# A change to a kernel

A Trainium2 kernel in raw Bass. Each change is traced through the code before it is run; then its result is given, and at the end why.

## The inputs

From the reference program:

~~~python
kernel_name = 'mk_seq_preln_d1_jaxref_r8_93c2b7'
_drawn_inputs = setup_inputs
def setup_inputs(seed: int=0):
    np.random.seed(seed)
    _w = jnp.asarray
    def _L0_attn_setup():
        import jax, jax.numpy as jnp
        import numpy as np
        B, T, D = (2, 256, 128)
        H, DH = (16, 64)
        BASE = 10000.0
        def _rotate_half(u):
            u1, u2 = (u[..., :u.shape[-1] // 2], u[..., u.shape[-1] // 2:])
            return jnp.concatenate((-u2, u1), axis=-1)
        def _rope_cos_sin(seq_len, dim, dtype):
            inv_freq = 1.0 / BASE ** (jnp.arange(0, dim, 2, dtype=jnp.float32) / dim)
            t = jnp.arange(seq_len, dtype=jnp.float32)
            freqs = jnp.einsum('i,j->ij', t, inv_freq)
            emb = jnp.concatenate((freqs, freqs), axis=-1)
            return (emb.astype(dtype), jnp.cos(emb).astype(dtype), jnp.sin(emb).astype(dtype))
        key = jax.random.key(seed)
        k1, k2, k3 = jax.random.split(key, 3)
        x = jax.random.normal(k1, (B, T, D), dtype=jnp.float32)
        qkv_w = jax.random.normal(k2, (3 * H * DH, D), dtype=jnp.float32) * np.sqrt(2.0 / (3 * H * DH))
        out_w = jax.random.normal(k3, (D, H * DH), dtype=jnp.float32) * np.sqrt(2.0 / D)
        return {'x': x, 'qkv_w': qkv_w, 'out_w': out_w}
    _L0_attn_in = _L0_attn_setup()
    def _L0_ffn_setup():
        import jax, jax.numpy as jnp
        import numpy as np
        CAPACITY_FACTOR = 1.25
        key = jax.random.key(seed)
        ks = jax.random.split(key, 6)
        B, S, H, E = (4, 512, 128, 8)
        scale = 1.0 / np.sqrt(H)
        return {'tokens': jax.random.normal(ks[0], (B, S, H), dtype=jnp.float32), 'gate_w': jax.random.normal(ks[1], (E, H), dtype=jnp.float32) * scale, 'w1': jax.random.normal(ks[2], (E, H, H), dtype=jnp.float32) * scale, 'b1': jax.random.normal(ks[3], (E, H), dtype=jnp.float32) * 0.01, 'w2': jax.random.normal(ks[4], (E, H, H), dtype=jnp.float32) * scale, 'b2': jax.random.normal(ks[5], (E, H), dtype=jnp.float32) * 0.01}
    _L0_ffn_in = _L0_ffn_setup()
    _d = {'L0_attn_x': _L0_attn_in['x'], 'L0_attn_qkv_w': _L0_attn_in['qkv_w'], 'L0_attn_out_w': _L0_attn_in['out_w'], 'L0_ffn_gate_w': _L0_ffn_in['gate_w'], 'L0_ffn_w1': _L0_ffn_in['w1'], 'L0_ffn_b1': _L0_ffn_in['b1'], 'L0_ffn_w2': _L0_ffn_in['w2'], 'L0_ffn_b2': _L0_ffn_in['b2']}
    _x0 = _d['L0_attn_x']
    _d['L0_attn_x'] = jax.random.normal(jax.random.fold_in(jax.random.key(seed), 1), (2, 1024, 128), dtype=_x0.dtype)
    del _x0
    return _d
def setup_inputs(seed=0):
    import zlib
    import numpy as np
    out = dict(_drawn_inputs(seed))
    spreads = {}
    factors = {}
    for name, (base, spread) in spreads.items():
        noise = np.random.default_rng([zlib.crc32(name.encode()), seed]).standard_normal(out[name].shape)
        drawn = base * np.exp(spread * noise) if base else spread * noise
        out[name] = jnp.asarray(drawn.astype(out[name].dtype))
    for name, factor in factors.items():
        out[name] = (out[name] * factor).astype(out[name].dtype)
    return out
~~~

## The kernel

This version passes the check below. Parts that the changes do not touch are left out, as marked.

~~~python
from contextlib import ExitStack
import concourse.bass as bass
from concourse import mybir
F32 = mybir.dt.float32
F32R = mybir.dt.float32r
BF16 = mybir.dt.bfloat16
I32 = mybir.dt.int32
ALU = mybir.AluOpType
ACT = mybir.ActivationFunctionType
AX = mybir.AxisListType
P = 128
MASKED = -3.0e38
EPS = 1e-5
UNITS = [(0, 0), (0, 1), (1, 0), (1, 1)]
KT = [4, 8, 4, 8]
T_OF = [0, 4, 12, 16]
T_STEP = 24
LAG = 3
S_STEP = 16
X_STEP = 8
J_STEP = 8
def step_order():
    events = [(u, ki) for u in range(4) for ki in range(KT[u])]
    extra = {
        (0, 0): [("J", 0)], (0, 1): [("J", 1)], (0, 2): [("J", 2)], (0, 3): [("Y", 1, 3), ("J", 3)],
        (1, 0): [("J", 4)], (1, 1): [("J", 5)], (1, 2): [("J", 6)], (1, 3): [("J", 7)],
        (1, 4): [("Y", 0, 0)], (1, 6): [("X", 0)], (1, 7): [("X", 1)],
        (2, 3): [("Y", 0, 1)],
        (3, 0): [("X", 2)], (3, 1): [("X", 3)], (3, 2): [("X", 4)], (3, 3): [("Y", 0, 2)],
        (3, 4): [("X", 5)], (3, 5): [("X", 6)], (3, 6): [("X", 7)],
    }
    order = []
    for n, (u, ki) in enumerate(events):
        order.append(("T", u, ki))
        order.append(("PV", 1 if n < LAG else 0, *events[n - LAG]))
        ahead = 1 if u == 3 else 0
        if UNITS[u][1] == 1:
            if ki < 4:
                order.append(("S", ahead, (u + 1) % 4, ki))
            if ki == 7:
                order.append(("S", ahead, (u + 2) % 4, 0))
        elif ki < 3:
            order.append(("S", 0, u + 1, ki + 1))
        order += extra.get((u, ki), [])
    return order
def exp_later(order):
    out = []
    held = [("S", 0, 1, 0)]
    for item in order:
        if item[0] == "S" and item[3] < 3:
            held.append(item)
            continue
        out.append(item)
        if item[0] == "T":
            out += held
            held = []
    return out
ORDER = step_order()
ACT_ORDER = exp_later(ORDER)
SHARED = [i for i in ORDER if i[0] in ("J", "X", "Y")]
def attention_moe_kernel(nc, x, qkv_wT, out_wT, gate_wT, w1T, b1T, w2T, b2, cos, sin, ident_in, mask_in, lower_in, out):
    N, D = x.shape
    TILES = N // P
    B = 2
    QT = TILES // B
    E = gate_wT.shape[1]
    CAP = int(1.25 * N / E)
    PAIRS = qkv_wT.shape[1] // 384
    HEADS = 2 * PAIRS
    STEPS = 2 * PAIRS
    x_v = x.rearrange("(t p) d -> p t d", p=P)
    out_v = out.rearrange("(t p) d -> p t d", p=P)
    with ExitStack() as ctx:
        def sb(name, shape, dt=F32):
            return ctx.enter_context(nc.sbuf_tensor(name, shape, dt))
        def ps(name, shape, dt=F32):
            return ctx.enter_context(nc.psum_tensor(name, shape, dt))
        def sem(name):
            return ctx.enter_context(nc.semaphore(name))
# ... lines 80 to 85 left out
        ident = sb("ident", [P, P])
        mask_f = sb("mask_f", [P, P])
        mask = sb("mask", [P, P], BF16)
        ident_b = sb("ident_b", [P, P], BF16)
# ... lines 90 to 98 left out
        xnT = sb("xnT", [P, N])
        qkv = sb("qkv", [P, QT, 384])
# ... lines 101 to 104 left out
        k_hi = sb("k_hi", [P, 2, 2, 1024], F32R)
        k_lo = sb("k_lo", [P, 2, 2, 1024], F32R)
# ... lines 107 to 112 left out
        pt_lo1 = sb("pt_lo1", [P, 3456], F32R)
        neg_max = sb("neg_max", [P, S_STEP])
        row_sum = sb("row_sum", [P, 4, 4])
        inv_sum = sb("inv_sum", [P, 4, 4])
        o_t = sb("o_t", [P, 2, 512])
        xn = roped[:, 0:4, :, :, :].rearrange("p t a b d -> p (t a) (b d)")
        s_ps = ps("s_ps", [P, 2, 1024])
        pt_ps = ps("pt_ps", [P, 2, 512])
        o_ps = ps("o_ps", [P, 512])
        m_ps = ps("m_ps", [P, 512])
        load_x = sem("load_x")
        load_c = sem("load_c")
        load_w = sem("load_w")
# ... lines 126 to 132 left out
        proj_done = sem("proj_done")
        qkv_ready = sem("qkv_ready")
# ... lines 135 to 137 left out
        qk_hi_ready = sem("qk_hi_ready")
        qk_ready = sem("qk_ready")
# ... lines 140 to 143 left out
        probs_ready = sem("probs_ready")
        pt_ready = sem("pt_ready")
        pt_hi_ready = sem("pt_hi_ready")
        pt_split = sem("pt_split")
# ... lines 148 to 151 left out
        y_added = sem("y_added")
# ... lines 153 to 192 left out
        def p_off(c, j):
            return sum((4 * c + i + 1) * P for i in range(j))
        def pt_cols(c, ki):
            start = 0
            for k in range(ki + 1):
                first = max(0, k - 4 * c)
                pad = 1 if first == 3 else 0
                width = (4 - first + pad) * P
                if k == ki:
                    return start, width, (first - pad) * P, pad * P
                start += width
        probs = [p0, p1]
        pt_hi = [pt_hi0, pt_hi1]
        pt_lo = [pt_lo0, pt_lo1]
        block = ctx.enter_context(nc.Block())
        def at(per_step, p, b, i):
            return p * (2 * per_step) + (b * per_step + i)
        def run(eng, step):
            for b in range(B):
                step(0, b, b == 0, False)
            with eng.Fori(1, PAIRS - 1) as p:
                for b in range(B):
                    step(p, b, False, False)
            for b in range(B):
                step(PAIRS - 1, b, False, b == 1)
        def skipped(item, first, last):
            back = item[0] in ("PV", "Y") and item[1] == 1
            ahead = item[0] in ("J", "X") or (item[0] == "S" and item[1] == 1)
            return (first and back) or (last and ahead)
        @block.sync
        def _(sp):
            sp.dma_start(y[:, 0:QT, :], x_v[:, 0:QT, :]).then_inc(load_x, 16)
            sp.dma_start(y[:, QT:TILES, :], x_v[:, QT:TILES, :]).then_inc(load_x, 16)
            sp.dma_start(ident[:, :], ident_in).then_inc(load_c, 16)
            sp.dma_start(w_qkv[:, :], qkv_wT).then_inc(load_w, 16)
            sp.dma_start(cos_s[:, :, :], cos).then_inc(load_c, 16)
# ... lines 229 to 233 left out
            sp.dma_start(w_gate[:, :], gate_wT).then_inc(load_o, 16)
            sp.wait_ge(y_added, 4 * STEPS)
            sp.dma_start(out_v, y[:, :, :]).then_inc(stored, 16)
            sp.wait_ge(stored, 16)
# ... lines 238 to 240 left out
                def load_expert(e):
                    sp.dma_start(w1_s, w1T[bass.ds(e, 1)].rearrange("a h f -> (a h) f")).then_inc(fw_load, 16)
                    sp.dma_start(w2_s, w2T[bass.ds(e, 1)].rearrange("a f g -> (a f) g")).then_inc(fw_load, 16)
                    sp.dma_start(b1c, b1T[bass.ds(e, 1)].rearrange("a f o -> (a f) o")).then_inc(fw_load, 16)
                    sp.dma_start(b2r, b2[bass.ds(e, 1)]).then_inc(fw_load, 16)
# ... lines 246 to 254 left out
        def _(pool):
            def rope(p, b, first):
                for hf in range(2):
                    t0 = 4 * hf
                    src = qkv[:, t0:t0 + 4, 0:256].rearrange("p t (s d) -> p t s d", d=64)
                    by_cos = rope_cos[:, :, :].rearrange("p t (s d) -> p t s d", d=64)
                    by_sin = rope_sin[:, :, :].rearrange("p t (s d) -> p t s d", d=64)
                    def table(tab, lo, n):
                        return tab[:, t0:t0 + 4, lo:lo + n].unsqueeze(2).to_broadcast([P, 4, 4, n])
                    def twice(a):
                        return a[:, :, :].rearrange("p t (s d) -> p (t s) d", d=64).unsqueeze(2).to_broadcast([P, 16, 2, 64])
                    pool.wait_ge(qkv_ready, at(J_STEP, p, b, 4 * hf + 4))
                    if first and hf == 0:
                        pool.wait_ge(load_c, 16 * 5)
                    else:
                        pool.wait_ge(rope_ready, at(2, p, b, hf))
                    pool.tensor_tensor(by_cos, src, table(cos_s, 0, 64), ALU.mult).then_inc(rope_part, 1)
                    pool.tensor_tensor(by_sin[:, :, :, 0:32], src[:, :, :, 32:64], table(sin_s, 0, 32),
                                       ALU.mult).then_inc(rope_part, 1)
# ... lines 274 to 278 left out
                    else:
                        pool.wait_ge(turned, at(X_STEP, p, b - 1, 6 + 2 * hf))
                    dst = roped[:, t0:t0 + 4, :, :, :].rearrange("p t s a d -> p (t s) a d")
                    pool.tensor_tensor(dst, twice(rope_cos), twice(rope_sin), ALU.add).then_inc(rope_ready, 1)
            def values(p, b, reused):
                v = qkv[:, :, 256:384].rearrange("p t (h d) -> p t h d", d=64)
                if reused:
                    pool.wait_ge(pv_done, at(4, p, b - 2, 4))
                dst = v_st[:, b, :, :, :]
                pool.tensor_tensor(dst[:, :, :, 0:64], v, ones[:, 0:1].unsqueeze(2).unsqueeze(3).to_broadcast(
                    [P, QT, 2, 64]), ALU.mult).then_inc(v_hi_ready, 1)
                pool.wait_ge(v_hi_ready, at(1, p, b, 1))
                pool.tensor_tensor(dst[:, :, :, 64:128], v, dst[:, :, :, 0:64], ALU.subtract).then_inc(v_ready, 1)
            pool.wait_ge(const_ready, 7)
            for b in range(B):
# ... lines 294 to 300 left out
        def _(act):
            def deviation(n):
                act.wait_ge(ln_step, n)
                nc.scalar.activation(sd[:, :], ve[:, :], ACT.Sqrt).then_inc(sd_ready, 1)
            def xn_copy(n0):
                for g in range(4):
                    act.wait_ge(xn_turned, n0 + g + 1)
                    nc.scalar.activation(xnT[:, 512 * g:512 * g + 512], pt_ps[:, g % 2, :],
                                         ACT.Copy).then_inc(xnT_ready, 1)
            def project(p, b, t, first):
                if t == 0 and not first:
                    act.wait_ge(rope_ready, at(2, p, b, 0))
                    act.wait_ge(v_ready, at(1, p, b, 0))
                act.wait_ge(proj_done, at(J_STEP, p, b, t + 1))
                nc.scalar.activation(qkv[:, t, :], m_ps[:, 0:384], ACT.Copy).then_inc(qkv_ready, 1)
            def high(p, b, xi, reused):
                h, hf, k = xi // 4, xi // 2 % 2, xi % 2
                if xi == 0 and reused:
                    act.wait_ge(scores_ready, at(S_STEP, p, b - 1, 0))
                act.wait_ge(turned, at(X_STEP, p, b, xi + 1))
                dst = (k_hi if k else q_st)[:, b % 2, h, 512 * hf:512 * hf + 512]
                nc.scalar.activation(dst, m_ps[:, :], ACT.Copy, scale=1.0 if k else 0.125).then_inc(qk_hi_ready, 1)
            def exps(p, b, u, j, early):
                c = UNITS[u][1]
                w = (4 * c + j + 1) * P
                if j == 0 and not early:
                    act.wait_ge(pt_ready, at(T_STEP, p, b, [-8, 0, 4, 12][u]))
                act.wait_ge(max_ready, at(S_STEP, p, b, 4 * u + j + 1))
                o = p_off(c, j)
                nc.scalar.activation(probs[c][:, o:o + w], s_ps[:, j % 2, 0:w], ACT.Exp,
                                     bias=neg_max[:, 4 * u + j:4 * u + j + 1],
                                     accum_out=row_sum[:, u, j:j + 1]).then_inc(probs_ready, 1)
            def step(p, b, first, last):
                start = first or (isinstance(p, int) and p == 0)
                pend = []
                for item in ACT_ORDER:
                    if skipped(item, first, last):
                        continue
                    if item[0] == "T":
                        _, u, ki = item
                        c = UNITS[u][1]
                        if ki == 0 and not (first and u < 2):
                            act.wait_ge(pv_done, at(4, p, b, u - 1))
                        act.wait_ge(pt_ready, at(T_STEP, p, b, T_OF[u] + ki + 1))
                        o, w, _, pad = pt_cols(c, ki)
                        nc.scalar.activation(pt_hi[c][:, o + pad:o + w], pt_ps[:, ki % 2, 0:w - pad],
                                             ACT.Copy).then_inc(pt_hi_ready, 1)
                    elif item[0] == "PV":
                        _, d, u, ki = item
                        if ki == KT[u] - 1:
                            if not (first and d == 0 and u < 2):
                                act.wait_ge(y_done, at(4, p, b - d, u - 1))
                            act.wait_ge(pv_done, at(4, p, b - d, u + 1))
                            nc.scalar.activation(o_t[:, u % 2, :], o_ps[:, :], ACT.Copy).then_inc(o_ready, 1)
                    elif item[0] == "S":
                        _, d, u, j = item
                        exps(p, b + d, u, j, first and d == 0 and u < 2)
                    elif item[0] == "J":
                        project(p, b + 1, item[1], False)
                    elif item[0] == "X":
                        high(p, b + 1, item[1], not first)
# ... lines 362 to 369 left out
            run(act, step)
            act.wait_ge(y_done, 4 * STEPS - 2)
            act.wait_ge(pv_done, 4 * STEPS)
            nc.scalar.activation(o_t[:, 1, :], o_ps[:, :], ACT.Copy).then_inc(o_ready, 1)
            deviation(2)
            xn_copy(4)
            act.wait_ge(gate_shift, 1)
            nc.scalar.activation(ex, lg, ACT.Exp).then_inc(gate_exp, 1)
            act.wait_ge(flag_ready, 1)
            kept = act.value_load(flag[0:1, 0:1], min_val=0, max_val=1)
            with act.If(kept):
                with act.Fori(0, E) as e:
                    act.wait_ge(fw_load, e * 64 + 64)
                    for g in range(4):
                        act.wait_ge(f_h, e * 4 + (g + 1))
                        nc.scalar.activation(z_s, o_ps[:, :], ACT.Identity, bias=b1c).then_inc(f_z, 1)
                        act.wait_ge(f_z, e * 4 + (g + 1))
                        nc.scalar.activation(e_s, z_s, ACT.Exp, scale=-1.0).then_inc(f_e, 1)
            act.nop()
        @block.vector
        def _(dve):
            def layernorm(k):
                for t in range(TILES):
                    nc.vector.bn_stats(stats[:, t, :], y[:, t, :]).then_inc(gate_step, 1)
                dve.wait_ge(gate_step, link[0] + TILES)
                for t in range(TILES):
                    nc.vector.bn_aggr(mean_var[:, t, :], stats[:, t, :]).then_inc(gate_step, 1)
                dve.wait_ge(gate_step, link[0] + 2 * TILES)
                link[0] += 2 * TILES
                nc.vector.tensor_scalar(ve[:, :], mean_var[:, :, 1], EPS, None, ALU.add).then_inc(ln_step, 1)
                dve.wait_ge(sd_ready, k)
                after(nc.vector.reciprocal(r0[:, :], sd[:, :]))
                after(nc.vector.tensor_tensor(r1[:, :], r0[:, :], r0[:, :], ALU.mult))
                after(nc.vector.tensor_tensor(r1[:, :], r1[:, :], ve[:, :], ALU.mult))
                after(nc.vector.tensor_scalar(r1[:, :], r1[:, :], -0.5, 1.5, ALU.mult, ALU.add))
                after(nc.vector.tensor_tensor(rstd[:, :], r0[:, :], r1[:, :], ALU.mult))
                for t in range(TILES):
                    ins = nc.vector.tensor_scalar(xn[:, t, :], y[:, t, :], mean_var[:, t, 0:1], rstd[:, t:t + 1],
                                                  ALU.subtract, ALU.mult)
                    ins.then_inc(xn_ready, 1)
            link = [0]
            def after(ins):
                ins.then_inc(gate_step, 1)
                link[0] += 1
                dve.wait_ge(gate_step, link[0])
            def low(p, b, xi):
                h, hf, k = xi // 4, xi // 2 % 2, xi % 2
                cols = slice(512 * hf, 512 * hf + 512)
                dve.wait_ge(qk_hi_ready, at(X_STEP, p, b, xi + 1))
                if k:
                    nc.vector.tensor_tensor(k_lo[:, b % 2, h, cols], m_ps[:, :], k_hi[:, b % 2, h, cols],
                                            ALU.subtract).then_inc(qk_ready, 1)
                else:
                    q = q_st[64:128, b % 2, h, cols]
                    nc.vector.scalar_tensor_tensor(out=q, in0=m_ps[64:128, :], scalar=0.125, in1=q,
                                                   op0=ALU.mult, op1=ALU.subtract).then_inc(qk_ready, 1)
            def maxes(p, b, u, j):
                w = (4 * UNITS[u][1] + j + 1) * P
                dve.wait_ge(scores_ready, at(S_STEP, p, b, 4 * u + j + 1))
                nc.vector.tensor_reduce(neg_max[:, 4 * u + j:4 * u + j + 1], s_ps[:, j % 2, 0:w], AX.X, ALU.max,
                                        negate=True).then_inc(max_ready, 1)
            def add_y(p, b, u):
                c = UNITS[u][1]
                dve.wait_ge(probs_ready, at(S_STEP, p, b, 4 * u + 4))
                nc.vector.reciprocal(inv_sum[:, u, :], row_sum[:, u, :]).then_inc(inv_ready, 1)
                dve.wait_ge(inv_ready, at(4, p, b, u + 1))
                dve.wait_ge(y_done, at(4, p, b, u + 1))
                for j in range(4):
                    rows = y[:, QT * (b % 2) + 4 * c + j, :]
                    ins = nc.vector.scalar_tensor_tensor(out=rows, in0=m_ps[:, j * P:(j + 1) * P],
                                                         scalar=inv_sum[:, u, j:j + 1], in1=rows,
                                                         op0=ALU.mult, op1=ALU.add)
                ins.then_inc(y_added, 1)
            def step(p, b, first, last):
                for item in ORDER:
                    if skipped(item, first, last):
                        continue
                    if item[0] == "T":
                        _, u, ki = item
                        c = UNITS[u][1]
                        o, w, _, pad = pt_cols(c, ki)
                        dve.wait_ge(pt_hi_ready, at(T_STEP, p, b, T_OF[u] + ki + 1))
                        nc.vector.tensor_tensor(pt_lo[c][:, o + pad:o + w], pt_ps[:, ki % 2, 0:w - pad],
                                                pt_hi[c][:, o + pad:o + w], ALU.subtract).then_inc(pt_split, 1)
                    elif item[0] == "S":
                        maxes(p, b + item[1], item[2], item[3])
                    elif item[0] == "Y":
                        if not (first and item[1] == 0 and item[2] == 0):
                            dve.wait_ge(y_added, at(4, p, b - item[1], item[2]))
                        add_y(p, b - item[1], item[2])
                    elif item[0] == "X":
                        low(p, b + 1, item[1])
            nc.vector.memset(ones[:, :], 1.0).then_inc(const_ready, 1)
# ... lines 463 to 465 left out
            dve.wait_ge(load_c, 16 * 5)
            nc.vector.tensor_copy(mask[:, :], mask_f[:, :]).then_inc(const_ready, 1)
            nc.vector.tensor_copy(ident_b[:, :], ident[:, :]).then_inc(const_ready, 1)
            dve.wait_ge(load_x, 32)
            layernorm(1)
            for xi in range(X_STEP):
                low(0, 0, xi)
            for j in range(4):
                maxes(0, 0, 0, j)
            maxes(0, 0, 1, 0)
            run(dve, step)
            dve.wait_ge(y_added, 4 * STEPS - 1)
            add_y(PAIRS - 1, 1, 3)
            dve.wait_ge(y_added, 4 * STEPS)
            layernorm(2)
            dve.wait_ge(gate_done, 1)
            logits = m_ps[:, 0:TILES * E].rearrange("p (t e) -> p t e", e=E)
            wide = [P, TILES, E]
            after(nc.vector.tensor_reduce(g_max, logits, AX.X, ALU.max))
            nc.vector.tensor_tensor(lg, logits, g_max.unsqueeze(2).to_broadcast(wide), ALU.subtract).then_inc(gate_shift, 1)
            dve.wait_ge(gate_exp, 1)
            after(nc.vector.tensor_reduce(g_sum, ex, AX.X, ALU.add))
# ... lines 488 to 490 left out
            own = pr.unsqueeze(3).to_broadcast([P, TILES, E, E])
            nc.vector.tensor_tensor(gt, other, own, ALU.is_gt).then_inc(gate_step, 1)
            link[0] += 1
            after(nc.vector.tensor_tensor(eq, other, own, ALU.is_equal))
# ... lines 495 to 497 left out
            after(nc.vector.tensor_scalar(sel, sel, 2.0, None, ALU.is_lt))
            nc.vector.tensor_reduce(cnt, sel.rearrange("p t e -> p e t"), AX.X, ALU.add).then_inc(count_part, 1)
            dve.wait_ge(count_done, 1)
            after(nc.vector.tensor_scalar(keep, m_ps[:, 256:256 + E], float(CAP), None, ALU.is_le))
# ... lines 502 to 505 left out
            with dve.If(kept):
                after(nc.vector.tensor_tensor(sel, sel, keep.unsqueeze(1).to_broadcast(wide), ALU.mult))
                after(nc.vector.tensor_tensor(wt, pr, sel, ALU.mult))
                with dve.Fori(0, E) as e:
                    nc.vector.tensor_copy(we.unsqueeze(2), wt[:, :, bass.ds(e, 1)]).then_inc(f_we, 1)
                    for g in range(4):
                        dve.wait_ge(f_e, e * 4 + (g + 1))
                        nc.vector.tensor_scalar(e_s, e_s, 1.0, None, ALU.add).then_inc(f_step, 1)
                        dve.wait_ge(f_step, e * 8 + (2 * g + 1))
                        nc.vector.reciprocal(e_s, e_s).then_inc(f_step, 1)
# ... lines 516 to 519 left out
                        for j in range(4):
                            rows = y[:, 4 * g + j, :]
                            ins = nc.vector.scalar_tensor_tensor(out=rows, in0=m_ps[:, j * P:(j + 1) * P],
                                                                 scalar=we[:, 4 * g + j:4 * g + j + 1], in1=rows,
                                                                 op0=ALU.mult, op1=ALU.add)
                        ins.then_inc(f_add, 1)
                        dve.wait_ge(f_add, e * 4 + (g + 1))
            dve.nop()
        @block.tensor
        def _(pe):
            def turn_xn(n0):
                for g in range(4):
                    pe.wait_ge(xn_ready, n0 + 4 * g + 4)
                    if g >= 2:
                        pe.wait_ge(xnT_ready, n0 // 4 + g - 1)
                    for t in range(4):
                        mm = nc.tensor.transpose(pt_ps[:, g % 2, t * P:(t + 1) * P], xn[:, 4 * g + t, :], ident[:, :])
                    mm.then_inc(xn_turned, 1)
            def shared_free(p, b, item):
                if item[0] == "J":
                    pe.wait_ge(qkv_ready, at(J_STEP, p, b, item[1] + 1))
                elif item[0] == "X":
                    pe.wait_ge(qk_ready, at(X_STEP, p, b, item[1] + 1))
                else:
                    pe.wait_ge(y_added, at(4, p, b, item[2] + 1))
            def project(p, b, t):
                w = w_qkv[:, bass.ds(p * 384, 384)] if b < 2 else w_qkv[:, bass.ds(p * 384 + 384, 384)]
                col = (QT * (b % 2) + t) * P
                nc.tensor.matmul(m_ps[:, 0:384], xnT[:, col:col + P], w, start=True, stop=True).then_inc(proj_done, 1)
            def turn(p, b, xi):
                h, hf, k = xi // 4, xi // 2 % 2, xi % 2
                pe.wait_ge(rope_ready, at(2, p, b, hf + 1))
                for t in range(4):
                    src = roped[:, 4 * hf + t, 2 * k + h, :, :].rearrange("p a d -> p (a d)")
                    mm = nc.tensor.transpose(m_ps[:, t * P:(t + 1) * P], src, ident[:, :])
                mm.then_inc(turned, 1)
            def scores(p, b, u, j, early):
                h, c = UNITS[u]
                qt = 4 * c + j
                width = (qt + 2) // 2 * 2 * P
                if not early:
                    pe.wait_ge(probs_ready, at(S_STEP, p, b, 4 * u + j - 1))
                if j == 0:
                    pe.wait_ge(qk_ready, at(X_STEP, p, b, [2, 4, 6, 8][u]))
                q = q_st[:, b % 2, h, qt * P:(qt + 1) * P]
                for lo in range(0, width, 512):
                    hi = min(lo + 512, width)
                    diag = lo <= qt * P < hi
                    o = s_ps[:, j % 2, lo:hi]
                    nc.tensor.matmul(o, q, k_hi[:, b % 2, h, lo:hi], start=True, stop=False)
                    mm = nc.tensor.matmul(o, q, k_lo[:, b % 2, h, lo:hi], start=False, stop=not diag)
                mm = nc.tensor.matmul(s_ps[:, j % 2, qt * P:(qt + 1) * P], ident_b[:, :], mask[:, :],
                                      start=False, stop=True)
                mm.then_inc(scores_ready, 1)
            def values(p, b, u, ki):
                h, c = UNITS[u]
                pe.wait_ge(pt_split, at(T_STEP, p, b, T_OF[u] + ki + 1))
                o, w, first_col, _ = pt_cols(c, ki)
                v = v_st[:, b % 2, ki, h, :]
                last = ki == KT[u] - 1
                nc.tensor.matmul(o_ps[:, first_col:512], v, pt_hi[c][:, o:o + w], start=(ki == 0), stop=False)
                mm = nc.tensor.matmul(o_ps[:, first_col:512], v, pt_lo[c][:, o:o + w], start=False, stop=last)
                if last:
                    mm.then_inc(pv_done, 1)
            def output(p, b, u):
                h = UNITS[u][0]
                pe.wait_ge(o_ready, at(4, p, b, u + 1))
                head = p * 2 + h if b >= 0 else p * 2 + (h - 2)
                w = w_out[:, bass.ds(head, 1), :].rearrange("p a d -> p (a d)")
                for j in range(4):
                    mm = nc.tensor.matmul(m_ps[:, j * P:(j + 1) * P], o_t[:, u % 2, j * P:(j + 1) * P], w,
                                          start=True, stop=True)
                mm.then_inc(y_done, 1)
            def step(p, b, first, last):
                before = (b, ("X", X_STEP - 1))
                for item in ORDER:
                    if skipped(item, first, last):
                        continue
                    if item[0] in ("J", "X", "Y"):
                        shared_free(p, *before)
                    if item[0] == "T":
                        _, u, ki = item
                        c = UNITS[u][1]
                        if ki == 0:
                            pe.wait_ge(probs_ready, at(S_STEP, p, b, 4 * u + 4))
                        if not (first and u == 0 and ki < 2):
                            pe.wait_ge(pt_split, at(T_STEP, p, b, T_OF[u] + ki - 1))
                        j0 = max(0, ki - 4 * c)
                        for j in range(j0, 4):
                            o = p_off(c, j) + ki * P
                            mm = nc.tensor.transpose(pt_ps[:, ki % 2, (j - j0) * P:(j - j0 + 1) * P],
                                                     probs[c][:, o:o + P], ident[:, :])
                        mm.then_inc(pt_ready, 1)
                    elif item[0] == "PV":
                        _, d, u, ki = item
                        if ki == 0:
                            if not (first and u == 0):
                                pe.wait_ge(o_ready, at(4, p, b, u))
                            if u == 0:
                                pe.wait_ge(v_ready, at(1, p, b, 1))
                        values(p, b - d, u, ki)
                    elif item[0] == "S":
                        scores(p, b + item[1], item[2], item[3], False)
                    elif item[0] == "J":
                        project(p, b + 1, item[1])
                        before = (b + 1, item)
                    elif item[0] == "X":
                        turn(p, b + 1, item[1])
                        before = (b + 1, item)
                    elif item[0] == "Y":
                        output(p, b - item[1], item[2])
                        before = (b - item[1], item)
            pe.wait_ge(load_c, 16 * 5)
            turn_xn(0)
            pe.wait_ge(xnT_ready, 4)
            pe.wait_ge(load_w, 16)
            pe.wait_ge(load_o, 48)
            pe.wait_ge(const_ready, 7)
            for t in range(QT):
                if t:
                    shared_free(0, 0, ("J", t - 1))
                project(0, 0, t)
            shared_free(0, 0, ("J", QT - 1))
            for xi in range(X_STEP):
                if xi:
                    shared_free(0, 0, ("X", xi - 1))
                turn(0, 0, xi)
            for j in range(4):
                scores(0, 0, 0, j, j < 2)
            scores(0, 0, 1, 0, False)
            run(pe, step)
            for ki in range(8 - LAG, 8):
                values(PAIRS - 1, 1, 3, ki)
            pe.wait_ge(y_added, 4 * STEPS - 1)
            output(PAIRS - 1, 1, 3)
            turn_xn(TILES)
            pe.wait_ge(y_added, 4 * STEPS)
            pe.wait_ge(xnT_ready, 8)
            for t in range(TILES):
                mm = nc.tensor.matmul(m_ps[:, t * E:(t + 1) * E], xnT[:, t * P:(t + 1) * P], w_gate[:, :],
                                      start=True, stop=True)
            mm.then_inc(gate_done, 1)
            pe.wait_ge(count_part, 1)
            nc.tensor.matmul(m_ps[:, 256:256 + E], ones[:, :], cnt, start=True, stop=True).then_inc(count_done, 1)
            pe.wait_ge(flag_ready, 1)
            kept = pe.value_load(flag[0:1, 0:1], min_val=0, max_val=1)
            with pe.If(kept):
                with pe.Fori(0, E) as e:
                    pe.wait_ge(fw_load, e * 64 + 64)
                    for g in range(4):
                        nc.tensor.matmul(o_ps[:, :], w1_s, xnT[:, 512 * g:512 * g + 512],
                                         start=True, stop=True).then_inc(f_h, 1)
                        pe.wait_ge(f_act, e * 4 + (g + 1))
                        for j in range(4):
                            o = m_ps[:, j * P:(j + 1) * P]
                            nc.tensor.matmul(o, hs[:, j * P:(j + 1) * P], w2_s, start=True, stop=False)
                            mm = nc.tensor.matmul(o, ones[0:1, :], b2r, start=False, stop=True)
                        mm.then_inc(f_y, 1)
                        pe.wait_ge(f_add, e * 4 + (g + 1))
            pe.nop()
def kernel(L0_attn_x, L0_attn_qkv_w, L0_attn_out_w, L0_ffn_gate_w, L0_ffn_w1, L0_ffn_b1, L0_ffn_w2, L0_ffn_b2):
# ... lines 681 to 684 left out
    nb, T, D = L0_attn_x.shape
    N = nb * T
    E = L0_ffn_gate_w.shape[0]
    HD = L0_attn_out_w.shape[1]
    DH = 64
# ... lines 690 to 712 left out
    args = [nc.dram_tensor(f"in_{k}", a.shape, mybir.dt.from_np(a.dtype), kind="ExternalInput").ap()
            for k, a in arrays.items()]
    out = nc.dram_tensor("out_y", (N, D), F32, kind="ExternalOutput").ap()
# ... lines 716 to 719 left out
~~~

## The check

Each version is built for the chip and then run in the instruction-level simulator with its race detector on. The run must end, and the outputs must be finite and agree with the reference within bounds. A version can fail by a data race, a semaphore race, a deadlock, NaN or inf, wrong values, a read of memory that it has not written, or a refusal by the build. The simulator fills memory that was never written with NaN and refuses most reads of bytes that still belong to an earlier tile.

## Change 1, to the kernel above

~~~diff
--- before.py
+++ after.py
@@ -57,7 +57,19 @@
     return out
 ORDER = step_order()
 ACT_ORDER = exp_later(ORDER)
-SHARED = [i for i in ORDER if i[0] in ("J", "X", "Y")]
+RING = 3
+SHARED = [i for i in ORDER if i[0] in ("T", "J", "X", "Y")]
+BANK = {item: n % RING for n, item in enumerate(SHARED)}
+def bank_before(item, first):
+    n, back = SHARED.index(item), 0
+    while True:
+        n -= 1
+        if n < 0:
+            if first:
+                return None
+            n, back = len(SHARED) - 1, 1
+        if BANK[SHARED[n]] == BANK[item] and not (first and SHARED[n][0] == "Y" and SHARED[n][1] == 1):
+            return SHARED[n], back
 def attention_moe_kernel(nc, x, qkv_wT, out_wT, gate_wT, w1T, b1T, w2T, b2, cos, sin, ident_in, mask_in, lower_in, out):
     N, D = x.shape
     TILES = N // P
@@ -117,9 +129,9 @@
         o_t = sb("o_t", [P, 2, 512])
         xn = roped[:, 0:4, :, :, :].rearrange("p t a b d -> p (t a) (b d)")
         s_ps = ps("s_ps", [P, 2, 1024])
-        pt_ps = ps("pt_ps", [P, 2, 512])
         o_ps = ps("o_ps", [P, 512])
-        m_ps = ps("m_ps", [P, 512])
+        ring_ps = ps("ring_ps", [P, RING, 512])
+        m_ps = ring_ps[:, 0, :]
         load_x = sem("load_x")
         load_c = sem("load_c")
         load_w = sem("load_w")
@@ -205,6 +217,11 @@
         pt_hi = [pt_hi0, pt_hi1]
         pt_lo = [pt_lo0, pt_lo1]
         block = ctx.enter_context(nc.Block())
+        def bank(item):
+            return ring_ps[:, BANK[item], :]
+        def s_cols(u, j):
+            wide = UNITS[u][1] == 1
+            return s_ps[:, j % 2, :] if wide else s_ps[:, j % 2, 512 * (j // 2):512 * (j // 2) + 512]
         def at(per_step, p, b, i):
             return p * (2 * per_step) + (b * per_step + i)
         def run(eng, step):
@@ -305,21 +322,21 @@
             def xn_copy(n0):
                 for g in range(4):
                     act.wait_ge(xn_turned, n0 + g + 1)
-                    nc.scalar.activation(xnT[:, 512 * g:512 * g + 512], pt_ps[:, g % 2, :],
+                    nc.scalar.activation(xnT[:, 512 * g:512 * g + 512], ring_ps[:, g % 2, :],
                                          ACT.Copy).then_inc(xnT_ready, 1)
             def project(p, b, t, first):
                 if t == 0 and not first:
                     act.wait_ge(rope_ready, at(2, p, b, 0))
                     act.wait_ge(v_ready, at(1, p, b, 0))
                 act.wait_ge(proj_done, at(J_STEP, p, b, t + 1))
-                nc.scalar.activation(qkv[:, t, :], m_ps[:, 0:384], ACT.Copy).then_inc(qkv_ready, 1)
+                nc.scalar.activation(qkv[:, t, :], bank(("J", t))[:, 0:384], ACT.Copy).then_inc(qkv_ready, 1)
             def high(p, b, xi, reused):
                 h, hf, k = xi // 4, xi // 2 % 2, xi % 2
                 if xi == 0 and reused:
                     act.wait_ge(scores_ready, at(S_STEP, p, b - 1, 0))
                 act.wait_ge(turned, at(X_STEP, p, b, xi + 1))
                 dst = (k_hi if k else q_st)[:, b % 2, h, 512 * hf:512 * hf + 512]
-                nc.scalar.activation(dst, m_ps[:, :], ACT.Copy, scale=1.0 if k else 0.125).then_inc(qk_hi_ready, 1)
+                nc.scalar.activation(dst, bank(("X", xi)), ACT.Copy, scale=1.0 if k else 0.125).then_inc(qk_hi_ready, 1)
             def exps(p, b, u, j, early):
                 c = UNITS[u][1]
                 w = (4 * c + j + 1) * P
@@ -327,7 +344,7 @@
                     act.wait_ge(pt_ready, at(T_STEP, p, b, [-8, 0, 4, 12][u]))
                 act.wait_ge(max_ready, at(S_STEP, p, b, 4 * u + j + 1))
                 o = p_off(c, j)
-                nc.scalar.activation(probs[c][:, o:o + w], s_ps[:, j % 2, 0:w], ACT.Exp,
+                nc.scalar.activation(probs[c][:, o:o + w], s_cols(u, j)[:, 0:w], ACT.Exp,
                                      bias=neg_max[:, 4 * u + j:4 * u + j + 1],
                                      accum_out=row_sum[:, u, j:j + 1]).then_inc(probs_ready, 1)
             def step(p, b, first, last):
@@ -343,7 +360,7 @@
                             act.wait_ge(pv_done, at(4, p, b, u - 1))
                         act.wait_ge(pt_ready, at(T_STEP, p, b, T_OF[u] + ki + 1))
                         o, w, _, pad = pt_cols(c, ki)
-                        nc.scalar.activation(pt_hi[c][:, o + pad:o + w], pt_ps[:, ki % 2, 0:w - pad],
+                        nc.scalar.activation(pt_hi[c][:, o + pad:o + w], bank(item)[:, 0:w - pad],
                                              ACT.Copy).then_inc(pt_hi_ready, 1)
                     elif item[0] == "PV":
                         _, d, u, ki = item
@@ -417,18 +434,18 @@
                 cols = slice(512 * hf, 512 * hf + 512)
                 dve.wait_ge(qk_hi_ready, at(X_STEP, p, b, xi + 1))
                 if k:
-                    nc.vector.tensor_tensor(k_lo[:, b % 2, h, cols], m_ps[:, :], k_hi[:, b % 2, h, cols],
+                    nc.vector.tensor_tensor(k_lo[:, b % 2, h, cols], bank(("X", xi)), k_hi[:, b % 2, h, cols],
                                             ALU.subtract).then_inc(qk_ready, 1)
                 else:
                     q = q_st[64:128, b % 2, h, cols]
-                    nc.vector.scalar_tensor_tensor(out=q, in0=m_ps[64:128, :], scalar=0.125, in1=q,
+                    nc.vector.scalar_tensor_tensor(out=q, in0=bank(("X", xi))[64:128, :], scalar=0.125, in1=q,
                                                    op0=ALU.mult, op1=ALU.subtract).then_inc(qk_ready, 1)
             def maxes(p, b, u, j):
                 w = (4 * UNITS[u][1] + j + 1) * P
                 dve.wait_ge(scores_ready, at(S_STEP, p, b, 4 * u + j + 1))
-                nc.vector.tensor_reduce(neg_max[:, 4 * u + j:4 * u + j + 1], s_ps[:, j % 2, 0:w], AX.X, ALU.max,
+                nc.vector.tensor_reduce(neg_max[:, 4 * u + j:4 * u + j + 1], s_cols(u, j)[:, 0:w], AX.X, ALU.max,
                                         negate=True).then_inc(max_ready, 1)
-            def add_y(p, b, u):
+            def add_y(p, b, u, item):
                 c = UNITS[u][1]
                 dve.wait_ge(probs_ready, at(S_STEP, p, b, 4 * u + 4))
                 nc.vector.reciprocal(inv_sum[:, u, :], row_sum[:, u, :]).then_inc(inv_ready, 1)
@@ -436,7 +453,7 @@
                 dve.wait_ge(y_done, at(4, p, b, u + 1))
                 for j in range(4):
                     rows = y[:, QT * (b % 2) + 4 * c + j, :]
-                    ins = nc.vector.scalar_tensor_tensor(out=rows, in0=m_ps[:, j * P:(j + 1) * P],
+                    ins = nc.vector.scalar_tensor_tensor(out=rows, in0=bank(item)[:, j * P:(j + 1) * P],
                                                          scalar=inv_sum[:, u, j:j + 1], in1=rows,
                                                          op0=ALU.mult, op1=ALU.add)
                 ins.then_inc(y_added, 1)
@@ -449,14 +466,14 @@
                         c = UNITS[u][1]
                         o, w, _, pad = pt_cols(c, ki)
                         dve.wait_ge(pt_hi_ready, at(T_STEP, p, b, T_OF[u] + ki + 1))
-                        nc.vector.tensor_tensor(pt_lo[c][:, o + pad:o + w], pt_ps[:, ki % 2, 0:w - pad],
+                        nc.vector.tensor_tensor(pt_lo[c][:, o + pad:o + w], bank(item)[:, 0:w - pad],
                                                 pt_hi[c][:, o + pad:o + w], ALU.subtract).then_inc(pt_split, 1)
                     elif item[0] == "S":
                         maxes(p, b + item[1], item[2], item[3])
                     elif item[0] == "Y":
                         if not (first and item[1] == 0 and item[2] == 0):
                             dve.wait_ge(y_added, at(4, p, b - item[1], item[2]))
-                        add_y(p, b - item[1], item[2])
+                        add_y(p, b - item[1], item[2], item)
                     elif item[0] == "X":
                         low(p, b + 1, item[1])
             nc.vector.memset(ones[:, :], 1.0).then_inc(const_ready, 1)
@@ -475,7 +492,7 @@
             maxes(0, 0, 1, 0)
             run(dve, step)
             dve.wait_ge(y_added, 4 * STEPS - 1)
-            add_y(PAIRS - 1, 1, 3)
+            add_y(PAIRS - 1, 1, 3, ("Y", 1, 3))
             dve.wait_ge(y_added, 4 * STEPS)
             layernorm(2)
             dve.wait_ge(gate_done, 1)
@@ -533,42 +550,53 @@
                     if g >= 2:
                         pe.wait_ge(xnT_ready, n0 // 4 + g - 1)
                     for t in range(4):
-                        mm = nc.tensor.transpose(pt_ps[:, g % 2, t * P:(t + 1) * P], xn[:, 4 * g + t, :], ident[:, :])
+                        mm = nc.tensor.transpose(ring_ps[:, g % 2, t * P:(t + 1) * P], xn[:, 4 * g + t, :], ident[:, :])
                     mm.then_inc(xn_turned, 1)
-            def shared_free(p, b, item):
-                if item[0] == "J":
+            def taken(p, b, item):
+                if item[0] == "T":
+                    pe.wait_ge(pt_split, at(T_STEP, p, b, T_OF[item[1]] + item[2] + 1))
+                elif item[0] == "J":
                     pe.wait_ge(qkv_ready, at(J_STEP, p, b, item[1] + 1))
                 elif item[0] == "X":
                     pe.wait_ge(qk_ready, at(X_STEP, p, b, item[1] + 1))
                 else:
                     pe.wait_ge(y_added, at(4, p, b, item[2] + 1))
+            def bank_free(p, b, item, first):
+                before = bank_before(item, first)
+                if before is None:
+                    pe.wait_ge(qk_ready, X_STEP)
+                    return
+                was, back = before
+                own = {"T": 0, "J": 1, "X": 1, "Y": -was[1] if was[0] == "Y" else 0}[was[0]]
+                taken(p, b - back + own, was)
             def project(p, b, t):
                 w = w_qkv[:, bass.ds(p * 384, 384)] if b < 2 else w_qkv[:, bass.ds(p * 384 + 384, 384)]
                 col = (QT * (b % 2) + t) * P
-                nc.tensor.matmul(m_ps[:, 0:384], xnT[:, col:col + P], w, start=True, stop=True).then_inc(proj_done, 1)
+                nc.tensor.matmul(bank(("J", t))[:, 0:384], xnT[:, col:col + P], w, start=True, stop=True).then_inc(proj_done, 1)
             def turn(p, b, xi):
                 h, hf, k = xi // 4, xi // 2 % 2, xi % 2
                 pe.wait_ge(rope_ready, at(2, p, b, hf + 1))
                 for t in range(4):
                     src = roped[:, 4 * hf + t, 2 * k + h, :, :].rearrange("p a d -> p (a d)")
-                    mm = nc.tensor.transpose(m_ps[:, t * P:(t + 1) * P], src, ident[:, :])
+                    mm = nc.tensor.transpose(bank(("X", xi))[:, t * P:(t + 1) * P], src, ident[:, :])
                 mm.then_inc(turned, 1)
             def scores(p, b, u, j, early):
                 h, c = UNITS[u]
                 qt = 4 * c + j
                 width = (qt + 2) // 2 * 2 * P
                 if not early:
-                    pe.wait_ge(probs_ready, at(S_STEP, p, b, 4 * u + j - 1))
+                    back = 4 if c == 0 and j >= 2 else 2
+                    pe.wait_ge(probs_ready, at(S_STEP, p, b, 4 * u + j + 1 - back))
                 if j == 0:
                     pe.wait_ge(qk_ready, at(X_STEP, p, b, [2, 4, 6, 8][u]))
                 q = q_st[:, b % 2, h, qt * P:(qt + 1) * P]
                 for lo in range(0, width, 512):
                     hi = min(lo + 512, width)
                     diag = lo <= qt * P < hi
-                    o = s_ps[:, j % 2, lo:hi]
+                    o = s_cols(u, j)[:, lo:hi]
                     nc.tensor.matmul(o, q, k_hi[:, b % 2, h, lo:hi], start=True, stop=False)
                     mm = nc.tensor.matmul(o, q, k_lo[:, b % 2, h, lo:hi], start=False, stop=not diag)
-                mm = nc.tensor.matmul(s_ps[:, j % 2, qt * P:(qt + 1) * P], ident_b[:, :], mask[:, :],
+                mm = nc.tensor.matmul(s_cols(u, j)[:, qt * P:(qt + 1) * P], ident_b[:, :], mask[:, :],
                                       start=False, stop=True)
                 mm.then_inc(scores_ready, 1)
             def values(p, b, u, ki):
@@ -581,33 +609,30 @@
                 mm = nc.tensor.matmul(o_ps[:, first_col:512], v, pt_lo[c][:, o:o + w], start=False, stop=last)
                 if last:
                     mm.then_inc(pv_done, 1)
-            def output(p, b, u):
+            def output(p, b, u, item):
                 h = UNITS[u][0]
                 pe.wait_ge(o_ready, at(4, p, b, u + 1))
                 head = p * 2 + h if b >= 0 else p * 2 + (h - 2)
                 w = w_out[:, bass.ds(head, 1), :].rearrange("p a d -> p (a d)")
                 for j in range(4):
-                    mm = nc.tensor.matmul(m_ps[:, j * P:(j + 1) * P], o_t[:, u % 2, j * P:(j + 1) * P], w,
+                    mm = nc.tensor.matmul(bank(item)[:, j * P:(j + 1) * P], o_t[:, u % 2, j * P:(j + 1) * P], w,
                                           start=True, stop=True)
                 mm.then_inc(y_done, 1)
             def step(p, b, first, last):
-                before = (b, ("X", X_STEP - 1))
                 for item in ORDER:
                     if skipped(item, first, last):
                         continue
-                    if item[0] in ("J", "X", "Y"):
-                        shared_free(p, *before)
+                    if item[0] in ("T", "J", "X", "Y"):
+                        bank_free(p, b, item, first)
                     if item[0] == "T":
                         _, u, ki = item
                         c = UNITS[u][1]
                         if ki == 0:
                             pe.wait_ge(probs_ready, at(S_STEP, p, b, 4 * u + 4))
-                        if not (first and u == 0 and ki < 2):
-                            pe.wait_ge(pt_split, at(T_STEP, p, b, T_OF[u] + ki - 1))
                         j0 = max(0, ki - 4 * c)
                         for j in range(j0, 4):
                             o = p_off(c, j) + ki * P
-                            mm = nc.tensor.transpose(pt_ps[:, ki % 2, (j - j0) * P:(j - j0 + 1) * P],
+                            mm = nc.tensor.transpose(bank(item)[:, (j - j0) * P:(j - j0 + 1) * P],
                                                      probs[c][:, o:o + P], ident[:, :])
                         mm.then_inc(pt_ready, 1)
                     elif item[0] == "PV":
@@ -622,13 +647,10 @@
                         scores(p, b + item[1], item[2], item[3], False)
                     elif item[0] == "J":
                         project(p, b + 1, item[1])
-                        before = (b + 1, item)
                     elif item[0] == "X":
                         turn(p, b + 1, item[1])
-                        before = (b + 1, item)
                     elif item[0] == "Y":
-                        output(p, b - item[1], item[2])
-                        before = (b - item[1], item)
+                        output(p, b - item[1], item[2], item)
             pe.wait_ge(load_c, 16 * 5)
             turn_xn(0)
             pe.wait_ge(xnT_ready, 4)
@@ -636,24 +658,27 @@
             pe.wait_ge(load_o, 48)
             pe.wait_ge(const_ready, 7)
             for t in range(QT):
-                if t:
-                    shared_free(0, 0, ("J", t - 1))
+                for was in range(t):
+                    if BANK["J", was] == BANK["J", t]:
+                        taken(0, 0, ("J", was))
                 project(0, 0, t)
-            shared_free(0, 0, ("J", QT - 1))
+            taken(0, 0, ("J", QT - 1))
             for xi in range(X_STEP):
-                if xi:
-                    shared_free(0, 0, ("X", xi - 1))
+                for was in range(xi):
+                    if BANK["X", was] == BANK["X", xi]:
+                        taken(0, 0, ("X", was))
                 turn(0, 0, xi)
             for j in range(4):
-                scores(0, 0, 0, j, j < 2)
+                scores(0, 0, 0, j, True)
             scores(0, 0, 1, 0, False)
             run(pe, step)
             for ki in range(8 - LAG, 8):
                 values(PAIRS - 1, 1, 3, ki)
             pe.wait_ge(y_added, 4 * STEPS - 1)
-            output(PAIRS - 1, 1, 3)
+            pe.wait_ge(pt_split, T_STEP * STEPS)
+            output(PAIRS - 1, 1, 3, ("Y", 1, 3))
+            pe.wait_ge(y_added, 4 * STEPS)
             turn_xn(TILES)
-            pe.wait_ge(y_added, 4 * STEPS)
             pe.wait_ge(xnT_ready, 8)
             for t in range(TILES):
                 mm = nc.tensor.matmul(m_ps[:, t * E:(t + 1) * E], xnT[:, t * P:(t + 1) * P], w_gate[:, :],
~~~

### Trace

**Step 1: the diff in order.**
- Header: `RING = 3`. `SHARED` now also holds the T items. New `BANK` and `bank_before(item, first)`.
- PSUM: `pt_ps` (2 banks) and `m_ps` (1) become `ring_ps` (3); `m_ps` is an alias of ring bank 0.
- Helpers: `bank(item)` and `s_cols(u, j)`, the latter giving narrow units four separate score banks.
- ACT: `xn_copy`, `project`, `high`, `exps` and the T copy read the ring or `s_cols`.
- DVE: `low`, `maxes`, `add_y` and the T split do likewise; `add_y` takes an item.
- PE: `shared_free` becomes `taken` and `bank_free`. The `before` variable and the old T wait on `pt_split` are removed. `scores` gets `back` 4 or 2. Prologue waits go per bank. The tail adds a `pt_split` wait and moves a `y_added` wait ahead of `turn_xn`.
- Left out: parts of the kernel body, `rope`, the ACT prologue and the host code.

**Step 2: space and legality.** `s_ps` is 2 x 1024 fp32, 4 banks; `o_ps` is 1; the ring is 3. That makes 8 banks, the same as 4+2+1+1 before. Each ring row is 512 fp32, one 2 KiB bank, so no matmul crosses a bank. A narrow `s_cols` is 512 columns, and `width` for qt=3 is 5//2*2*128 = 512, which fits.

**Step 3: the bank table.** `SHARED` by index, with bank = index mod 3:
0 T00, 1 J0, 2 T01, 3 J1, 4 T02, 5 J2, 6 T03, 7 Y(1,3), 8 J3, 9 T10, 10 J4, 11 T11, 12 J5, 13 T12, 14 J6, 15 T13, 16 J7, 17 T14, 18 Y(0,0), 19 T15, 20 T16, 21 X0, 22 T17, 23 X1, 24–27 T20–T23, 28 Y(0,1), 29 T30, 30 X2, 31 T31, 32 X3, 33 T32, 34 X4, 35 T33, 36 Y(0,2), 37 T34, 38 X5, 39 T35, 40 X6, 41 T36, 42 X7, 43 T37.
There are 44 entries. Within a step the predecessor is index-3. Across the wrap: T00 (bank 0) follows X7, J0 (bank 1) follows T37, T01 (bank 2) follows T36.

**Step 4: scores with the new distance.** Can PE overwrite scores that are still being read? For u=2, j=2 (step index 10), half 1 of row 0 was last used by the wide u=1, j=2 (index 6). The wait is 4*2+2+1-4 = 7, so index 6 has been exponentiated. For u=1, j=0 (index 4), both halves of row 0 are written; indices 0 and 2 used them, and the wait is 3, covering both. u=2, j=0 waits for 7, covering index 6. In the prologue the four narrow scores land in four different banks, so `True` for all needs no wait. ACT follows DVE through `max_ready`, so `probs_ready` covers both readers.

**Step 5: prologue ring.** J banks are 1,0,2,2,1,0,2,1. Each J waits for all earlier J's in its bank. `taken(0, 0, ("J", QT - 1))` then gives `qkv_ready` 8 before any X. `turn_xn(0)` used banks 0 and 1, and `xnT_ready` 4 frees them. X items wait in the same way among themselves.

**Step 6: first step.** T00, J0 and T01 find n < 0 with `first`, so they wait for `qk_ready` 8: all prologue X items have been read by DVE, and ACT before it. J4 (index 10) skips Y(1,3) and finds T02; the wait is on `pt_split` 3. That matches what was executed, since `skipped` drops Y(1,3) there.

**Step 7: a middle step.** Take p=3, b=1. T00 follows X7, back 1, own 1: `qk_ready` >= at(8,3,1,8) = 48+16 = 64. The preceding step ran X for b=1 of p=3, reaching 64. J0 follows T37 with back 1: `pt_split` >= at(24,3,0,24) = 168, produced by that preceding step. T02 follows J0, own 1: `qkv_ready` >= at(8,3,2,1) = 65, and this step's J0, for the next b, supplies it. J4 follows Y(1,3): `y_added` >= at(4,3,0,4) = 28, right. Does ACT or DVE order invert a dependency? `exp_later` moves only S items, past the next T; T, J, X and Y keep their order, so each predecessor comes earlier on its reader too. The middle steps can proceed.

**Step 8: the last step.** Does `bank_before` know that J and X vanish there? `skipped` drops them through `(last and ahead)`, where `ahead = item[0] in ("J", "X")`. `bank_before(item, first)` excludes only Y(1,3) on the first step; neither it nor `bank_free(p, b, item, first)` receives `last`. PAIRS = 3*16*64/384 = 8, so the last step is p=7, b=1.
- T00: X7 with back 1, `qk_ready` >= at(8,7,1,8) = 128. The preceding step's X items supply it.
- T01: T36 with back 1, `pt_split` >= at(24,7,0,23) = 359, supplied.
- T02 (index 4, bank 1): the backward search passes index 3 (bank 0) and 2 (bank 2) and returns J0 (index 1), back 0. `own` for J is 1, so the call is `taken(7, 2, ("J", 0))`, which waits for `qkv_ready` >= at(8,7,2,1) = 112+17 = 129.

**Step 9: can 129 be reached?** The only visible increment of `qkv_ready` is ACT's `project`, one for each J. The loop runs J for 15 of the 16 steps, 8 each: 120. The prologue adds 8, matching PE's eight projections; the ACT call itself is in the left-out lines. The total is 128. A further `project` would also wait for `proj_done` 129, and PE issues only 128 projections. In the last step ACT skips J0 by the same `skipped`. So PE stops before T02's transposes. ACT then waits at T02 for `pt_ready`, DVE for `pt_hi_ready`, and sync for `y_added` 64. The old code avoided this because `before` advanced only over executed items.

**Step 10: remaining places.** The tail puts Y(1,3) in bank 1 behind `pt_split` 384, covering T37, and `turn_xn(TILES)` behind `y_added` 64. Both are ordered, but PE never gets there. The T copy and split read `bank(item)` on ACT and then DVE, chained by `pt_hi_ready`, so they do not collide in a bank. Each semaphore examined keeps a single incrementing engine.

**Step 11: weighing.** No race or illegal operand was found before the last step. The wait for `qkv_ready` 129 against 128 available increments is certain on every schedule. The forecast is a hang: PE stops at T02 of the final step and the other engines stop behind it.

Verdict before the run: it deadlocks (chance of passing: 2 in 100).

### Result

The version deadlocked.

~~~text
DeadlockException: Deadlock detected!
simulate(): machine quiescent with 31 timeline(s) still parked — deadlock:
  core 0 I-1206: parked on SemWait { wait: SyncWait { sync_type: semaphore, id: 122, ant_name: Some("pt_ready"), wait_mode: sem_ge_imm, wait_value: Some(363), wait_reg: None }, receive_overhead_ns: 8 }
  core 0 I-2337: parked on SemWait { wait: SyncWait { sync_type: semaphore, id: 123, ant_name: Some("pt_hi_ready"), wait_mode: sem_ge_imm, wait_value: Some(363), wait_reg: None }, receive_overhead_ns: 7 }
  core 0 I-4777: parked on SemWait { wait: SyncWait { sync_type: semaphore, id: 111, ant_name: Some("qkv_ready"), wait_mode: sem_ge_imm, wait_value: Some(129), wait_reg: None }, receive_overhead_ns: 29 }
[cut]
~~~

## Trying a fix

Steps 8 and 9 found this fault. I-4777 is PE's wait for `qkv_ready` 129, one above the 128 available. I-1206 is ACT's wait for `pt_ready` 363 and I-2337 is DVE's for `pt_hi_ready` 363, both the final T02: 336+24+3. The rest of the message is cut.

~~~diff
--- before.py
+++ after.py
@@ -61,5 +61,5 @@
 SHARED = [i for i in ORDER if i[0] in ("T", "J", "X", "Y")]
 BANK = {item: n % RING for n, item in enumerate(SHARED)}
-def bank_before(item, first):
+def bank_before(item, first, last):
     n, back = SHARED.index(item), 0
     while True:
@@ -69,6 +69,12 @@
                 return None
             n, back = len(SHARED) - 1, 1
-        if BANK[SHARED[n]] == BANK[item] and not (first and SHARED[n][0] == "Y" and SHARED[n][1] == 1):
+        if BANK[SHARED[n]] != BANK[item]:
+            continue
+        if not skipped(SHARED[n], first, last and back == 0):
             return SHARED[n], back
+def skipped(item, first, last):
+    back = item[0] in ("PV", "Y") and item[1] == 1
+    ahead = item[0] in ("J", "X") or (item[0] == "S" and item[1] == 1)
+    return (first and back) or (last and ahead)
 def attention_moe_kernel(nc, x, qkv_wT, out_wT, gate_wT, w1T, b1T, w2T, b2, cos, sin, ident_in, mask_in, lower_in, out):
     N, D = x.shape
@@ -233,8 +239,4 @@
             for b in range(B):
                 step(PAIRS - 1, b, False, b == 1)
-        def skipped(item, first, last):
-            back = item[0] in ("PV", "Y") and item[1] == 1
-            ahead = item[0] in ("J", "X") or (item[0] == "S" and item[1] == 1)
-            return (first and back) or (last and ahead)
         @block.sync
         def _(sp):
@@ -562,6 +564,6 @@
                 else:
                     pe.wait_ge(y_added, at(4, p, b, item[2] + 1))
-            def bank_free(p, b, item, first):
-                before = bank_before(item, first)
+            def bank_free(p, b, item, first, last):
+                before = bank_before(item, first, last)
                 if before is None:
                     pe.wait_ge(qk_ready, X_STEP)
@@ -624,5 +626,5 @@
                         continue
                     if item[0] in ("T", "J", "X", "Y"):
-                        bank_free(p, b, item, first)
+                        bank_free(p, b, item, first, last)
                     if item[0] == "T":
                         _, u, ki = item
~~~

The search now passes over the J and X items that the last step drops, but keeps those of the step before. T02 then follows T37 with `pt_split` 360, T03 follows T00, T11 follows T01, and T20 follows Y(0,0) with `y_added` 61; each is supplied earlier. No bank, semaphore or instruction is added. The remaining risk is a race in the tail or in left-out lines that the hang hid; the recount of printed waits found none. Chance of passing: 88 in 100.

The patched version passed the check.

The run confirms that the last step now ends and that the outputs agree with the reference; it was not run on a chip. It tests all hunks together. The patch cures the fault: `bank_before` now applies the same `skipped` as the engines, with `last and back == 0` so that the step before keeps its J and X items. The ring of three banks and the new score distances stay. No other printed place needs mending.

## Why change 1 failed

The rule comes from the code: a wait must not exceed the increments issued, so a computed predecessor must be an item that was issued. Before the change `before` advanced only over executed items, and the T items had their own wait on `pt_split`, which never named a J or X.

A chip would hang too, since the missing increment does not exist; the Trainium skill (Debugging Trainium Hangs) lists unsatisfiable semaphore waits as a hang cause.

The trace in hindsight. Steps 8 and 9 decided it, and they hold. The bank table of step 3, the middle-step values 64, 168, 65 and 28, and the last-step 128 and 359 also recount correctly.

Step 9 touched left-out lines for the ACT prologue call, but the printed PE code alone bounds the projections at 128. The score distances of step 4 ran in the fifteen steps before the hang, but the tail of step 10 was not reached by the first run. The patched version keeps those lines and passed the check.

To carry over. When a wait on the previous user of a rotating buffer, such as a PSUM bank, is computed from a static list, check the first and last trips against the rule that skips items: every predecessor returned must be one that was really issued.
